# Attention phase: PSUM split into three score banks and three maxima banks, with score hand-offs counted per half unit and the shift stores released piece by piece

A Trainium2 kernel in raw Bass, reviewed for correctness before it was run.

## The reference

~~~python
import numpy as np
import jax
import jax.numpy as jnp
def _softmax(x, axis=-1):
    return jax.nn.softmax(x, axis=axis)
def _gelu(x):
    return jax.nn.gelu(x, approximate=True)
def _silu(x):
    return jax.nn.silu(x)
def _sigmoid(x):
    return jax.nn.sigmoid(x)
def _layernorm(x, axis=-1, eps=1e-05):
    m = jnp.mean(x, axis=axis, keepdims=True)
    v = jnp.var(x, axis=axis, keepdims=True)
    return (x - m) / jnp.sqrt(v + eps)
def _scatter_add(tgt, idx, src, axis=0):
    return tgt.at[idx].add(src)
def _segment_sum(src, seg, n):
    return jax.ops.segment_sum(src, seg, n)
kernel_name = 'mk_seq_preln_d1_jaxref_r4_c9e25c'
def setup_inputs(seed: int=0):
    np.random.seed(seed)
    _w = jnp.asarray
    def _L0_attn_setup():
        import jax, jax.numpy as jnp
        import numpy as np
        B, S, D, H, R = (2, 512, 256, 16, 64)
        HD = D // H
        VOCAB = 2 * R + 1
        key = jax.random.key(seed)
        ks = jax.random.split(key, 7)
        s = 0.02
        return {'x': jax.random.normal(ks[0], (B, S, D), jnp.float32), 'W_qkv': jax.random.normal(ks[1], (D, 3 * D), jnp.float32) * s, 'b_qkv': jnp.zeros((3 * D,), jnp.float32), 'W_out': jax.random.normal(ks[2], (D, D), jnp.float32) * s, 'b_out': jnp.zeros((D,), jnp.float32), 'rel_emb_k': jax.random.normal(ks[3], (VOCAB, HD), jnp.float32) * s, 'rel_emb_v': jax.random.normal(ks[4], (VOCAB, HD), jnp.float32) * s}
    _L0_attn_in = _L0_attn_setup()
    def _L0_ffn_setup():
        import jax, jax.numpy as jnp
        import numpy as np
        BLOCK = 16
        _GRID = jnp.array([0.0, 0.5, 1.0, 1.5, 2.0, 3.0, 4.0, 6.0], dtype=jnp.float32)
        _MID = jnp.array([0.25, 0.75, 1.25, 1.75, 2.5, 3.5, 5.0], dtype=jnp.float32)
        def fp4_quant_dequant(x):
            shape = x.shape
            xb = x.reshape(shape[:-1] + (shape[-1] // BLOCK, BLOCK))
            scale = jnp.max(jnp.abs(xb), axis=-1, keepdims=True) / 6.0
            scale = jnp.maximum(scale, jnp.float32(1e-12))
            xn = xb / scale
            idx = jnp.searchsorted(_MID, jnp.abs(xn))
            q = _GRID[idx] * jnp.sign(xn) * scale
            return q.reshape(shape)
        def fp4_linear(x, w):
            xq = fp4_quant_dequant(x)
            wq = fp4_quant_dequant(w)
            return jnp.einsum('bsk,nk->bsn', xq, wq)
        key = jax.random.key(seed)
        k1, k2, k3, k4 = jax.random.split(key, 4)
        H, I = (256, 704)
        x = jax.random.normal(k1, (4, 1024, H), dtype=jnp.float32)
        w_gate = jax.random.normal(k2, (I, H), dtype=jnp.float32) * 0.02
        w_up = jax.random.normal(k3, (I, H), dtype=jnp.float32) * 0.02
        w_down = jax.random.normal(k4, (H, I), dtype=jnp.float32) * 0.02
        return {'x': x, 'w_gate': w_gate, 'w_up': w_up, 'w_down': w_down}
    _L0_ffn_in = _L0_ffn_setup()
    _d = {'L0_attn_x': _L0_attn_in['x'], 'L0_attn_W_qkv': _L0_attn_in['W_qkv'], 'L0_attn_b_qkv': _L0_attn_in['b_qkv'], 'L0_attn_W_out': _L0_attn_in['W_out'], 'L0_attn_b_out': _L0_attn_in['b_out'], 'L0_attn_rel_emb_k': _L0_attn_in['rel_emb_k'], 'L0_attn_rel_emb_v': _L0_attn_in['rel_emb_v'], 'L0_ffn_w_gate': _L0_ffn_in['w_gate'], 'L0_ffn_w_up': _L0_ffn_in['w_up'], 'L0_ffn_w_down': _L0_ffn_in['w_down']}
    _x0 = _d['L0_attn_x']
    _d['L0_attn_x'] = jax.random.normal(jax.random.fold_in(jax.random.key(seed), 1), (2, 2048, 256), dtype=_x0.dtype)
    del _x0
    return _d
def reference(L0_attn_x, L0_attn_W_qkv, L0_attn_b_qkv, L0_attn_W_out, L0_attn_b_out, L0_attn_rel_emb_k, L0_attn_rel_emb_v, L0_ffn_w_gate, L0_ffn_w_up, L0_ffn_w_down):
    def _L0_attn_ref(x, W_qkv, b_qkv, W_out, b_out, rel_emb_k, rel_emb_v):
        import jax, jax.numpy as jnp
        import numpy as np
        B, S, D, H, R = (2, 512, 256, 16, 64)
        HD = D // H
        VOCAB = 2 * R + 1
        b, s, d = x.shape
        hd = d // H
        idx = jnp.arange(s)
        dist = jnp.clip(idx[None, :] - idx[:, None], -R, R) + R
        pe_k = rel_emb_k[dist]
        pe_v = rel_emb_v[dist]
        qkv = (x @ W_qkv + b_qkv).reshape(b, s, 3, H, hd)
        qkv = jnp.transpose(qkv, (2, 0, 3, 1, 4))
        q, k, v = (qkv[0], qkv[1], qkv[2])
        q = q / jnp.sqrt(jnp.asarray(hd, x.dtype))
        score = jnp.einsum('bhqd,bhkd->bhqk', q, k) + jnp.einsum('bhqd,qkd->bhqk', q, pe_k)
        attn = jax.nn.softmax(score, axis=-1)
        ctx = jnp.einsum('bhqk,bhkd->bhqd', attn, v) + jnp.einsum('bhqk,qkd->bhqd', attn, pe_v)
        ctx = jnp.transpose(ctx, (0, 2, 1, 3)).reshape(b, s, d)
        return ctx @ W_out + b_out
    def _L0_ffn_ref(x, w_gate, w_up, w_down):
        import jax, jax.numpy as jnp
        import numpy as np
        BLOCK = 16
        _GRID = jnp.array([0.0, 0.5, 1.0, 1.5, 2.0, 3.0, 4.0, 6.0], dtype=jnp.float32)
        _MID = jnp.array([0.25, 0.75, 1.25, 1.75, 2.5, 3.5, 5.0], dtype=jnp.float32)
        def fp4_quant_dequant(x):
            shape = x.shape
            xb = x.reshape(shape[:-1] + (shape[-1] // BLOCK, BLOCK))
            scale = jnp.max(jnp.abs(xb), axis=-1, keepdims=True) / 6.0
            scale = jnp.maximum(scale, jnp.float32(1e-12))
            xn = xb / scale
            idx = jnp.searchsorted(_MID, jnp.abs(xn))
            q = _GRID[idx] * jnp.sign(xn) * scale
            return q.reshape(shape)
        def fp4_linear(x, w):
            xq = fp4_quant_dequant(x)
            wq = fp4_quant_dequant(w)
            return jnp.einsum('bsk,nk->bsn', xq, wq)
        gate = fp4_linear(x, w_gate)
        y = fp4_linear(x, w_up)
        h = jax.nn.silu(gate) * y
        return fp4_linear(h, w_down)
    x = L0_attn_x
    x = x + _L0_attn_ref(_layernorm(x, axis=-1), L0_attn_W_qkv, L0_attn_b_qkv, L0_attn_W_out, L0_attn_b_out, L0_attn_rel_emb_k, L0_attn_rel_emb_v)
    x = x + _L0_ffn_ref(_layernorm(x, axis=-1), L0_ffn_w_gate, L0_ffn_w_up, L0_ffn_w_down)
    return x
_drawn_inputs = setup_inputs
def setup_inputs(seed=0):
    import zlib
    import numpy as np
    out = dict(_drawn_inputs(seed))
    spreads = {'L0_attn_b_qkv': (0.0, 0.1), 'L0_attn_b_out': (0.0, 0.1)}
    factors = {'L0_attn_W_qkv': 8.0, 'L0_attn_rel_emb_k': 8.0, 'L0_attn_rel_emb_v': 8.0}
    for name, (base, spread) in spreads.items():
        noise = np.random.default_rng([zlib.crc32(name.encode()), seed]).standard_normal(out[name].shape)
        drawn = base * np.exp(spread * noise) if base else spread * noise
        out[name] = jnp.asarray(drawn.astype(out[name].dtype))
    for name, factor in factors.items():
        out[name] = (out[name] * factor).astype(out[name].dtype)
    return out
~~~

## The kernel before

This version passed the check below.

Parts that the change does not touch are left out, as marked.

~~~python
from contextlib import ExitStack
import numpy as np
import concourse.bass as bass
from concourse import mybir
F32, BF16, I32 = mybir.dt.float32, mybir.dt.bfloat16, mybir.dt.int32
ALU = mybir.AluOpType
ACT = mybir.ActivationFunctionType
AX = mybir.AxisListType
P = 128
B, S, D, H, R = 2, 2048, 256, 16, 64
HD = D // H
FFN = 704
QBLK = 16
HG = 4
NG = H // HG
GRP = B * NG
NQ = 512
QB = S // NQ
CH = NQ // P
KT = S // P
HALF = P // 2
EPS = 1e-5
PART_Q = (0, 0, 1, 0, 2, 1)
PART_K = (0, 1, 0, 2, 0, 1)
NR = len(PART_Q) * HD
NRL, NRH = NR + 3, NR + 6
VC = HD + 2
VWIDE = 32
DREL = 2 * P
SKEW = 3 * P
# ... lines 31 to 34 left out
BF = 1.5 * 2.0 ** 22
def semaphores(nc, ctx, names):
    out = []
    for n in names.split():
        n, _, k = n.partition("*")
        out.append([ctx.enter_context(nc.semaphore(f"{n}{i}")) for i in range(int(k))] if k
                   else ctx.enter_context(nc.semaphore(n)))
# ... lines 42 to 45 left out
class Chain:
    def __init__(self, eng, sem, base=0):
        self.eng, self.sem, self.base, self.n = eng, sem, base, 0
    def mark(self, ins):
        self.n += 1
        ins.then_inc(self.sem, 1)
    def hold(self):
        self.eng.wait_ge(self.sem, self.base + self.n)
    def link(self, ins):
        self.mark(ins)
        self.hold()
def projections(nc, c, x, w_qkv, b_qkv, rel_k, rel_v, dr, io):
    NBLK = S // NQ
    N = B * NBLK
    BANKS = 4
# ... lines 61 to 63 left out
    with ExitStack() as ctx:
        def sb(name, shape, dt=F32):
            return ctx.enter_context(nc.sbuf_tensor(name, shape, dt))
# ... lines 67 to 93 left out
        psT = ctx.enter_context(nc.psum_tensor("psT", [P, 2, NQ], F32))
        psP = ctx.enter_context(nc.psum_tensor("psP", [P, BANKS, NQ], F32))
        psV = ctx.enter_context(nc.psum_tensor("psV", [P, CH, D], F32))
# ... lines 97 to 99 left out
        def _(pool):
# ... lines 101 to 136 left out
            for n in range(N):
# ... lines 138 to 140 left out
                for bank in range(BANKS):
                    third(n, bank)
                    if n in (1, 2):
                        wait_alone(pool, passed, p3_ready, n * BANKS + bank + 1)
                        g.memset(io.keys[NR:NRH, n - 1, bank], 1.0).then_inc(k_keys, 1)
                        wait_alone(pool, passed, k_keys, 4 + (n - 1) * BANKS + bank + 1)
                if n == 3:
                    wait_alone(pool, passed, p3_ready, (n + 1) * BANKS)
                    g.memset(io.keys[NR:NRH, :, :, HALF:P].rearrange("r a h c -> r (a h) c"), 0.0).then_inc(k_keys, 1)
                    wait_alone(pool, passed, k_keys, 5 + 2 * BANKS)
                    g.memset(io.keys[NR:NRL, :, :, HALF:P].rearrange("r a h c -> r (a h) c"), 1.0).then_inc(k_keys, 1)
                    wait_alone(pool, passed, k_keys, 6 + 2 * BANKS)
        @block.sync
        def _(sp):
# ... lines 155 to 178 left out
            for n in range(N):
# ... lines 180 to 188 left out
                if n == 1:
                    sp.wait_ge(k_f, 32)
                    src = bass.AP(dr.rel_v.tensor, dr.rel_v[0:1, :].offset, [[HD, P], [1, P * HD]])
                    sp.dma_start(c.tv[:].rearrange("p y d -> p (y d)"), src).then_inc(k_toe, 16)
                if n in (2, 3):
                    sp.wait_ge(k_parts, 1)
# ... lines 195 to 205 left out
        @block.scalar
        def _(act):
            a = nc.scalar
            def deviation(n):
                act.wait_ge(ln_var, n + 1)
                a.activation(std[:, n % 2], mv[:, n % 2, :, 1], ACT.Sqrt).then_inc(ln_std, 1)
            def turned(n):
                for cc in range(2):
                    act.wait_ge(xt_ready, 2 * n + cc + 1)
                    a.copy(xnT[:, n % 2, cc, :], psT[:, cc, :]).then_inc(xt_copied, 1)
            def first(n, bank):
                act.wait_ge(proj_ready, n * BANKS + bank + 1)
                if n:
                    act.wait_ge(set_out[bank], stores_of(bank, n))
                a.activation(parts[:, bank, 0, :], psP[:, bank, :], ACT.Identity, bias=bias[:, bank:bank + 1]).then_inc(p1_ready, 1)
            def second(n, bank):
                act.wait_ge(res_ready, n * BANKS + bank + 1)
                a.copy(parts[:, bank, 1, :], res[:, bank, :]).then_inc(p2_ready, 1)
            deviation(0)
            turned(0)
            act.wait_ge(b_ready, 2)
            for n in range(N):
                more = n + 1 < N
# ... lines 229 to 241 left out
        def _(dve):
# ... lines 243 to 269 left out
            def values(n):
                b, j = divmod(n, NBLK)
                t0 = b * KT
                for i in range(CH):
                    dve.wait_ge(v_ready, n * (CH // 2) + i // 2 + 1)
                    src = psV[:, i, :].rearrange("p (h d) -> p h d", h=H)
                    if i:
                        v.tensor_copy(vheads[:, t0 + CH * j + i, :, 0:HD], src).then_inc(v_taken, 1)
                    else:
                        v.tensor_copy(vheads[HALF:P, t0 + CH * j, :, 0:HD], src[HALF:P]).then_inc(v_taken, 1)
                        v.tensor_copy(vheads[0:HALF, t0 + CH * (j + 1) % KT, :, 0:HD], src[0:HALF]).then_inc(v_taken, 1)
            def relative_tables():
                dve.wait_ge(k_dma, 16 * 4)
# ... lines 283 to 369 left out
class Dram:
    def __init__(self, nc):
        def d(name, shape, dt=F32):
            return nc.dram_tensor(name, shape, dt).ap()
# ... lines 374 to 378 left out
class Consts:
    def __init__(self, nc, ctx):
        def sb(name, shape, dt=F32):
            return ctx.enter_context(nc.sbuf_tensor(name, shape, dt))
# ... lines 383 to 389 left out
        self.side = sb("side", [P, 2, P])
        self.rel_rows = sb("rel_rows", [NR, DREL], BF16)
STEPS = 16
BAND_STEPS, MIX_STEPS = 2, 3
EDGES = {0: (0, slice(0, HALF), slice(HALF, P), 0), QB - 1: (1, slice(HALF, P), slice(0, HALF), CH - 1)}
MIXED = [
# ... lines 396 to 399 left out
UNITS = 2 * STEPS
VALUE_STEPS = STEPS - BAND_STEPS
LOW_T = KT
KDMAS = 6
APER = 4
APAIRS = HG * CH
ROUND = APAIRS * APER
RSTEP = 4
RUNITS = APAIRS // 4
SEQ = UNITS + RUNITS
PSTEP = 8
ORDER = (
    "SMSMVMSMSMMM", "SMSMMSMMSMMD", "SMSMVMMBSSM", "SMSSMSVM",
    "SMSSMSMVRM", "SMSSMSVRM", "SMSSMSMVRM", "SMSSMSVRM",
    "SMSSMSMVMP", "SMSSMSMVMP", "SMSSMSMVFMP", "SMSSMSMVMP",
    "SMSSMSVMF", "SMSSMSVMT", "SMSSMSVM", "SMSSMSVM",
)
RATE = tuple(x.count("M") for x in ORDER)
ASTEPS = 13
AHEAD = sum(RATE[ASTEPS:])
assert sum(RATE) == ROUND
def place(n, ends=False):
    return n if ends else n + min(max(n // 2 - RSTEP, 0), RUNITS)
def rel_place(k):
    return 2 * (RSTEP + k) + 2 + k
def first_of(it):
    return it * SEQ + RUNITS
def attention(nc, c, dr, io):
    with ExitStack() as ctx:
        def sb(name, shape, dt=F32):
            return ctx.enter_context(nc.sbuf_tensor(name, shape, dt))
        (passed, skew_out, skew_in, edge_zeroed, shift_in, unit_ready,
         unit_done, pv_done, band_read, side_cut, band_mixed,
         m_edge, max_ready, max_taken, m_dve, m_pool, shift_copied, negm_ready, pos_ready, den_ready, rden_ready,
         turn_ready, rel_max, misc_taken,
         shift_ready, ctx_copied,
         norm_ready, ctx_out) = semaphores(
            nc, ctx,
            "passed skew_out skew_in edge_zeroed shift_in*4 unit_ready "
            "unit_done pv_done band_read side_cut band_mixed m_edge max_ready max_taken m_dve m_pool shift_copied negm_ready "
            "pos_ready den_ready rden_ready turn_ready rel_max misc_taken "
            "shift_ready ctx_copied "
            "norm_ready ctx_out")
        keys, qs, vals, keys_in, q_in = io.keys, io.qs, io.vals, io.keys_in, io.q_in
        rel = sb("rel_scores", [P, APAIRS, DREL])
        near = sb("rel_near", [P, APAIRS, 2, P])
        probs = sb("probs", [P, 4, 2, NQ])
        band = sb("band_probs", [P, 2, HG, CH, P])
        relp = sb("rel_products", [P, 2, NQ])
        amax = sb("amax", [P, APAIRS, APER])
        relm = sb("rel_max_of", [P, APAIRS])
        rcol = sb("rden_cols", [P, APAIRS])
        negm = sb("negm", [P, 3, APAIRS])
        shift = sb("shift", [2 * APAIRS, 3, P], BF16)
        sres = sb("shift_res", [2 * APAIRS, 2, P])
        ctxs = sb("ctx_sum", [P, NQ])
        rden = sb("rden", [P, NQ])
        psS = ctx.enter_context(nc.psum_tensor("psS", [P, 4, NQ], F32))
        psA = ctx.enter_context(nc.psum_tensor("psA", [P, 2, NQ], F32))
        psC = ctx.enter_context(nc.psum_tensor("psC", [P, NQ], F32))
        psM = ctx.enter_context(nc.psum_tensor("psM", [P, NQ], F32))
        block = ctx.enter_context(nc.Block())
        def values_of(g, tile, h):
            v0 = ((g // NG * KT + tile % KT) * H + g % NG * HG + h) * VC
            return vals[:, v0:v0 + (HD + 1 if tile > KT else VWIDE)]
        def edges_before(it, g, qb):
            return 2 * g + (1 if qb == 0 else 2)
        @block.sync
        def _(sp):
            def load_keys(g, par, rows):
                io.load_keys(sp, dr, g, par, rows)
            def load_queries(g, qb):
                io.load_queries(sp, dr, g, qb)
            def turn_diagonals(m, turned):
                wait_alone(sp, passed, unit_done, turned)
                sp.dma_start(skew_rows(dr.skew)[:, :, 0:DREL], rel[:]).then_inc(skew_out, 16)
                wait_alone(sp, passed, skew_out, (m + 1) * 16)
                for e in range(2):
                    sp.dma_start(near[:, :, e, :], skew_diagonals(dr.skew, e)).then_inc(skew_in, 16)
            def store_shift(qb):
                for r in range(3):
                    sp.dma_start(qs[NR + r:NRH:3, qb], shift[:, r, :]).then_inc(shift_in[qb], 16)
            def store_context(g, qb):
                wait_alone(sp, passed, norm_ready, g * QB + qb + 2)
                sp.dma_start(ctx_rows(g, qb), rden[:].rearrange("p (i t) -> p i t", i=CH)).then_inc(ctx_out, 16)
            def iteration(g, qb, before=None, last=False):
                it = g * QB + qb
                ends = last and qb == QB - 1
                g1, qb1 = (g + 1, 0) if qb == QB - 1 else (g, qb + 1)
                wait_alone(sp, passed, unit_ready, first_of(it) + 1)
                if not (last and qb >= QB - 2):
                    g2, qb2 = (g, qb + 2) if qb < 2 else (g + 1, qb - 2)
                    load_queries(g2, qb2)
                if qb < 3 and not last:
                    wait_alone(sp, passed, keys_in, (g * KDMAS + KDMAS + 2 * qb) * 16)
                    load_keys(g + 1, (g + 1) % 2, (2 * qb, 2 * qb + 1))
                if before is not None:
                    store_context(before, (qb - 1) % QB)
                if not ends:
                    turn_diagonals(it + 1, first_of(it) + rel_place(RUNITS - 1) + 1 + 2)
                    wait_alone(sp, passed, shift_ready, it + 2)
                    store_shift(qb1)
            def ctx_rows(g, qb):
                b, gg = g // NG, g % NG
                return dr.ctx[bass.ds(b * KT + qb * CH, CH), :, gg, :].rearrange("i p t -> p i t")
            turn_diagonals(0, RUNITS + 2)
            wait_alone(sp, passed, shift_ready, 1)
            store_shift(0)
            iteration(0, 0)
            for g in range(GRP - 1):
                for qb in range(1, QB):
                    iteration(g, qb, g)
                if g < GRP - 2:
                    iteration(g + 1, 0, g)
            for qb in range(QB):
                iteration(GRP - 1, qb, GRP - 1 if qb else GRP - 2, True)
            store_context(GRP - 1, QB - 1)
            wait_alone(sp, passed, ctx_out, 16 * (GRP * QB + 1))
        @block.gpsimd
        def _(pool):
# ... lines 520 to 524 left out
            def cut_shift(m):
                wait_alone(pool, passed, shift_copied, m + 1)
                p = nc.gpsimd
                p.tensor_copy(shift[:, 0, :], sres[:, 0, :]).then_inc(m_pool, 1)
                wait_alone(pool, passed, m_pool, m * 3 + 1)
                p.tensor_sub(sres[:, 1, :], sres[:, 0, :], shift[:, 0, :]).then_inc(m_pool, 1)
                wait_alone(pool, passed, m_pool, m * 3 + 2)
                p.tensor_copy(shift[:, 1, :], sres[:, 1, :]).then_inc(m_pool, 1)
                wait_alone(pool, passed, m_pool, m * 3 + 3)
                p.tensor_sub(shift[:, 2, :], sres[:, 1, :], shift[:, 1, :]).then_inc(shift_ready, 1)
            def mix_band(g, it, qb):
                p = nc.gpsimd
                wait_alone(pool, passed, band_read, it + 1)
                for e in range(2):
                    both = band[:, e].rearrange("p h u q -> p (h u) q")
                    p.tensor_mul(both, both, c.side[:, e, None, :].broadcast_to([P, APAIRS, P])).then_inc(side_cut, 1)
                wait_alone(pool, passed, side_cut, it * 2 + 2)
                if qb in EDGES:
                    e, far, _, u = EDGES[qb]
                    p.memset(band[far, e, :, u, :], 0.0).then_inc(m_edge, 1)
                    wait_alone(pool, passed, m_edge, edges_before(it, g, qb))
                p.tensor_add(band[:, 0].rearrange("p h u q -> p (h u q)"), band[:, 0].rearrange("p h u q -> p (h u q)"),
                             band[:, 1].rearrange("p h u q -> p (h u q)")).then_inc(band_mixed, 1)
            def iteration(g, qb):
                it = g * QB + qb
# ... lines 550 to 557 left out
        def _(pe):
            t = nc.tensor
            def maxima(g, par, qb):
                first = (g * QB + qb) * ROUND
                for n in range(ROUND):
                    pair, k = divmod(n, APER)
                    h, u = divmod(pair, CH)
                    yield first, n, h, u, k, par
            def max_product(qb, item):
                first, n, h, u, k, par = item
                pe.wait_ge(max_taken, first + n + 1)
                c0 = k * NQ
                t.matmul(psA[:, n % 2, :], qs[0:NR, qb, h, u * P:(u + 1) * P], keys[0:NR, par, h, c0:c0 + NQ],
                         start=True, stop=True).then_inc(max_ready, 1)
            def misc_base(it):
                return it * 3 + 1
            def rel_products(m, qb, k, at):
                pe.wait_ge(unit_done, at + 1)
                for i in range(4):
                    bank = psS[:, 2 * (k % 2) + i // 2, :]
                    ins = t.matmul(bank[:, (i % 2) * DREL:(i % 2 + 1) * DREL], qs[0:NR, qb, k, i * P:(i + 1) * P], c.rel_rows[:],
                                   start=True, stop=True, skip_group_check=True)
                ins.then_inc(unit_ready, 1)
            def far_values(g, qb, step, ends=False):
                pe.wait_ge(unit_done, first_of(g * QB + qb) + place(2 * step + 1, ends) + 1 + 2)
                for o, tile, q0, k in pieces(qb, step):
                    for h in range(HG):
                        n = 2 * step + h // 2
                        v = values_of(g, tile, h)
                        ins = t.matmul(psC[32 * h:32 * h + v.shape[1], q0:q0 + k], v,
                                       probs[:, n % 4, h % 2, o:o + k], start=False, stop=False, skip_group_check=True)
                ins.then_inc(pv_done, 1)
            def turn_maxima(m):
                pe.wait_ge(negm_ready, m + 1)
# ... lines 592 to 606 left out
            def iteration(g, par, qb, gp, first=False, last=False):
                it = g * QB + qb
                base = first_of(it)
                ends = last and qb == QB - 1
                g1, par1, qb1 = (g + 1, 1 - par, 0) if qb == QB - 1 else (g, par, qb + 1)
                g2, par2, qb2 = (g, par, qb + 2) if qb < 2 else (g + 1, 1 - par, qb - 2)
                qp = (qb - 1) % QB
                todo = [] if ends else [(qb1, x) for x in maxima(g1, par1, qb1)][AHEAD:]
                ahead = [] if last and qb >= QB - 2 else [(qb2, x) for x in maxima(g2, par2, qb2)][:AHEAD]
                def some(k):
                    for _ in range(min(k, len(todo))):
                        max_product(*todo.pop(0))
                def start_ahead():
                    assert not todo
                    if ahead:
                        todo.extend(ahead)
                        pe.wait_ge(q_in[qb2], (g2 + 1) * 6 * 16)
                        if qb2 == 0:
                            pe.wait_ge(keys_in, (g2 + 1) * KDMAS * 16)
                def unit_free(n):
                    pe.wait_ge(unit_done, base + place(n, ends) + 1)
                def near_half(n, half):
                    e, c2 = divmod(n, 2)
                    if half == 0:
                        unit_free(n)
                    h = 2 * c2 + half
                    bank = psS[:, 2 * (place(n, ends) % 2) + half, :]
                    if n == 0 and half == 0:
                        if qb in EDGES:
                            pe.wait_ge(edge_zeroed, edges_before(it, g, qb))
                        else:
                            pe.wait_ge(skew_in, (it + 1) * 32)
                    for u in range(CH):
                        t.matmul(bank[:, u * P:(u + 1) * P], near[:, h * CH + u, e, :], c.ident[:], start=(u == 0), stop=False,
                                 is_transpose=True, skip_group_check=True)
                    if n == 0 and half == 0:
                        pe.wait_ge(shift_in[qb], (g + 1) * 3 * 16)
                    for u in range(CH):
                        tile = (LOW_T if e == 0 else 1) + CH * qb + u
                        c0, nr = ring_col(tile), rows_of(tile)
                        ins = t.matmul(bank[:, u * P:(u + 1) * P], keys[0:nr, par, h, c0:c0 + P], qs[0:nr, qb, h, u * P:(u + 1) * P],
                                       start=False, stop=(u == CH - 1), skip_group_check=True)
                    if half == 1:
                        ins.then_inc(unit_ready, 1)
                def far_half(n, half):
                    if half == 0:
                        unit_free(n)
                    step = n // 2
                    h = 2 * (n % 2) + half
                    bank = psS[:, 2 * (place(n, ends) % 2) + half, :]
                    for o, tile, q0, k in pieces(qb, step):
                        c0, nr = ring_col(tile), rows_of(tile)
                        ins = t.matmul(bank[:, o:o + k], keys[0:nr, par, h, c0:c0 + P],
                                       qs[0:nr, qb, h, q0:q0 + k], start=True, stop=True, skip_group_check=True)
                    if half == 1:
                        ins.then_inc(unit_ready, 1)
                def band_values():
                    pe.wait_ge(unit_done, base + 2 * BAND_STEPS + 2)
                    pe.wait_ge(ctx_copied, it + 1)
                    for u in range(CH):
                        for e in (1, 0):
                            for h in range(HG):
                                v = values_of(g, (LOW_T if e == 0 else 1) + CH * qb + u, h)
                                ins = t.matmul(psC[32 * h:32 * h + v.shape[1], u * P:(u + 1) * P], v,
                                         band[:, e, h, u, :], start=(u == 0 and e == 1), stop=False, skip_group_check=True)
                    ins.then_inc(band_read, 1)
                def positions(cc, half):
                    if half == 0:
                        pe.wait_ge(misc_taken, misc_base(it) + cc)
                        if cc == 0:
                            pe.wait_ge(norm_ready, it + 1)
                            pe.wait_ge(band_mixed, it + 1)
                    src = band[:, 0].rearrange("p h u (b q) -> p (h u) b q", q=4)
                    for r in range(4 * half, 4 * half + 4):
                        for side in range(2):
                            block = 16 * cc + 2 * r + side
                            y = P - 4 - 4 * block
                            ins = t.matmul(psM[64 * side:64 * side + 64, r * 64:(r + 1) * 64].rearrange("p (x q) -> p x q", q=4),
                                           c.tv[:, y:y + 4, :].rearrange("p y d -> p (y d)"), src[:, :, block, :],
                                           start=True, stop=True, skip_group_check=True)
                    if half == 1:
                        ins.then_inc(pos_ready, 1)
                def fold_positions(cc):
                    pe.wait_ge(misc_taken, misc_base(it) + cc + 1)
                    for side in range(2):
                        for h in range(HG):
                            src = relp[:, cc % 2, :].rearrange("p (h u r q) -> p h u r q", h=HG, u=CH, q=4)[:, h]
                            out = psC[32 * h:32 * h + 32, :].rearrange("p (u c r s q) -> p u c r s q", u=CH, c=2, r=8, s=2)
                            t.matmul(out[:, :, cc, :, side, :], c.fold[:, side, :], src, start=False, stop=False, skip_group_check=True)
# ... lines 696 to 736 left out
            pe.wait_ge(q_in[0], 6 * 16)
            for k in range(RUNITS):
                rel_products(0, 0, k, k)
            for item in maxima(0, 0, 0):
# ... lines 741 to 754 left out
        def _(act):
            a = nc.scalar
            def copy_context(it):
                act.wait_ge(pv_done, (it + 1) * VALUE_STEPS + 2)
                act.wait_ge(norm_ready, it + 1)
                a.copy(ctxs[:], psC[:]).then_inc(ctx_copied, 1)
            def copy_shift(m):
                act.wait_ge(turn_ready, m + 1)
                a.copy(sres[:, 0, :], psM[0:2 * APAIRS, 0:P]).then_inc(shift_copied, 1)
            def copy_rel(m, k, at):
                if k == 0:
                    act.wait_ge(skew_out, m * 16)
                act.wait_ge(rel_max, m * RUNITS)
                act.wait_ge(unit_ready, at + 1)
                a.copy(rel[:, 4 * k:4 * k + 4, :].rearrange("p (b x) r -> p b (x r)", b=2),
                       psS[:, 2 * (k % 2):2 * (k % 2) + 2, :]).then_inc(unit_done, 1)
            def iteration(g, qb, first=False, last=False):
                it = g * QB + qb
                base = first_of(it)
                ends = last and qb == QB - 1
                for n in range(UNITS):
                    if n == 2 * ASTEPS + 2 and not ends:
                        copy_shift(it + 1)
                    if n == 2 and not first:
                        copy_context(it - 1)
                    act.wait_ge(unit_ready, base + place(n, ends) + 1)
                    src = psS[:, 2 * (place(n, ends) % 2):2 * (place(n, ends) % 2) + 2, :]
                    if n < 2 * BAND_STEPS:
                        e, c2 = divmod(n, 2)
                        ins = a.activation(band[:, e, 2 * c2:2 * c2 + 2].rearrange("p h u q -> p h (u q)"), src, ACT.Exp)
                    else:
                        if n % 2 == 0:
                            act.wait_ge(pv_done, it * VALUE_STEPS + n // 2 - BAND_STEPS + 1)
                        ins = a.activation(probs[:, n % 4], src, ACT.Exp)
                    ins.then_inc(unit_done, 1)
                    if n % 2 == 1 and RSTEP <= n // 2 < RSTEP + RUNITS and not ends:
                        k = n // 2 - RSTEP
                        copy_rel(it + 1, k, base + rel_place(k))
                if ends:
                    copy_context(it)
            act.sem_inc(unit_done, 2)
            act.sem_inc(ctx_copied, 1)
            for k in range(RUNITS):
                copy_rel(0, k, k)
            copy_shift(0)
            iteration(0, 0, first=True)
            for g in range(GRP - 1):
                for qb in range(1, QB):
                    iteration(g, qb)
                if g < GRP - 2:
                    iteration(g + 1, 0)
            for qb in range(QB):
                iteration(GRP - 1, qb, last=True)
        @block.vector
        def _(dve):
            v = nc.vector
            def take(first, n):
                dve.wait_ge(max_ready, first + n + 1)
                pair, k = divmod(n, APER)
                v.reduce_max(amax[:, pair, k:k + 1], psA[:, n % 2, :], AX.X).then_inc(max_taken, 1)
            def rel_maxima(m, qb, k, at):
                dve.wait_ge(unit_done, at + 1 + 2)
                v.tensor_reduce(relm[:, CH * k:CH * k + CH], rel[:, CH * k:CH * k + CH, 0:P], AX.X, ALU.max,
                                negate=True).then_inc(rel_max, 1)
            def minus_max(m, g, qb):
                dve.wait_ge(max_taken, (m + 1) * ROUND + 2)
                dve.wait_ge(rel_max, (m + 1) * RUNITS)
                v.tensor_reduce(negm[:, 0, :], amax[:], AX.X, ALU.max, negate=True).then_inc(m_dve, 1)
                v.tensor_copy(negm[:, 2, :], rel[:, :, P - 1]).then_inc(m_dve, 1)
                dve.wait_ge(m_dve, 2 * m + 2)
                v.scalar_tensor_tensor(negm[:, 1, :], relm[:], 0.0, negm[:, 0, :], ALU.min, ALU.add).then_inc(negm_ready, 1)
            def invert(it):
                dve.wait_ge(den_ready, it + 1)
                v.reciprocal(rcol[:], psM[:, 0:APAIRS]).then_inc(misc_taken, 1)
            def normalise(it):
# ... lines 830 to 832 left out
            def iteration(g, qb, first=False, last=False):
                it = g * QB + qb
                base = first_of(it)
                ends = last and qb == QB - 1
                g1, qb1 = (g + 1, 0) if qb == QB - 1 else (g, qb + 1)
                todo = [] if ends else [((it + 1) * ROUND, n) for n in range(AHEAD, ROUND)]
                ahead = [] if last and qb >= QB - 2 else [((it + 2) * ROUND, n) for n in range(AHEAD)]
                def mask_positions(cc):
                    dve.wait_ge(pos_ready, it * 2 + cc + 1)
# ... lines 842 to 844 left out
                for step in range(STEPS):
                    if step == ASTEPS:
                        assert not todo
                        if not ends:
                            minus_max(it + 1, g1, qb1)
                            dve.wait_ge(negm_ready, it + 2)
                        todo.extend(ahead)
                    if step == 2 and not first:
                        invert(it - 1)
                    if step in (PSTEP + 2, PSTEP + 4):
                        mask_positions((step - PSTEP) // 2 - 1)
                    for k in range(RATE[step]):
                        if todo:
                            take(*todo.pop(0))
                        if step == 3 and k == 0 and not first:
                            normalise(it - 1)
                        if RSTEP < step <= RSTEP + RUNITS and k == 2 and not ends:
                            j = step - RSTEP - 1
                            rel_maxima(it + 1, qb1, j, base + rel_place(j))
                if ends:
                    invert(it)
                    normalise(it)
            dve.sem_inc(max_taken, 2)
            dve.sem_inc(misc_taken, 1)
            dve.sem_inc(ctx_out, 16)
            dve.sem_inc(norm_ready, 1)
            for k in range(RUNITS):
                rel_maxima(0, 0, k, k)
            for n in range(ROUND):
                take(0, n)
            minus_max(0, 0, 0)
            dve.wait_ge(negm_ready, 1)
            for n in range(AHEAD):
                take(ROUND, n)
            iteration(0, 0, first=True)
            for g in range(GRP - 1):
# ... lines 881 to 886 left out
def pieces(qb, step):
    t = CH * qb
    if step < BAND_STEPS + MIX_STEPS:
        o = 0
        for j, low, u, k in MIXED[step - BAND_STEPS]:
            yield o, (LOW_T if low else 0) + t + j, u * P, k * P
            o += k * P
    else:
        j = step - BAND_STEPS - MIX_STEPS + 5
        yield 0, t + j, 0, NQ
class HeadData:
    def __init__(self, nc, ctx):
        self.keys = ctx.enter_context(nc.sbuf_tensor("keys", [NRH, 2, HG, S], BF16))
        self.qs = ctx.enter_context(nc.sbuf_tensor("queries", [NRH, QB, HG, NQ], BF16))
        self.vals = ctx.enter_context(nc.sbuf_tensor("vals", [P, B * KT * H * VC + VWIDE - VC], F32))
        self.keys_in, self.q_in = semaphores(nc, ctx, "keys_in q_in*4")
    def load_keys(self, sp, dr, g, par, rows):
        for r in rows:
            p = PART_K[r]
# ... lines 906 to 916 left out
FT = -(-FFN // P)
FLAST = FFN - (FT - 1) * P
GU = FFN // 2
TINY = 1e-12
# ... lines 921 to 934 left out
def ffn(nc, c, x, b_qkv, rel_v, w_out, b_out, w_gate, w_up, w_down, dr, out):
    NT = B * S // P
    with ExitStack() as ctx:
        def sb(name, shape, dt=F32):
            return ctx.enter_context(nc.sbuf_tensor(name, shape, dt))
# ... lines 940 to 971 left out
        psO = ctx.enter_context(nc.psum_tensor("psO", [P, NQ], F32))
        psD = ctx.enter_context(nc.psum_tensor("psD", [P, NQ], F32))
        psG = ctx.enter_context(nc.psum_tensor("psG", [P, 4, NQ], F32))
        psH = ctx.enter_context(nc.psum_tensor("psH", [P, 2, NQ], F32))
# ... lines 976 to 978 left out
        DVE_ORDER = "HXHXHXHXHHHXXHXXHXXXXXXXXHY"
# ... lines 980 to 1074 left out
        @block.scalar
        def _(act):
            a = nc.scalar
            def deviation(m, k):
                act.wait_ge(var_ready, m + 1)
                a.activation(sd[:, k, 0:1], mv[:, k, 1:2], ACT.Sqrt).then_inc(std_ready, 1)
            def turned_x(m, k):
                act.wait_ge(xT_ready, m + 1)
                a.copy(xqT[:, k].rearrange("p c t -> p (c t)"), psH[:, 1, D:2 * D]).then_inc(xT_copied, 1)
            def turned_h(m, k):
                act.wait_ge(hT_ready, m + 1)
                a.copy(hqT[:, k, 0:4].rearrange("p c t -> p (c t)"), psH[:, 0, :])
                a.copy(hqT[:, k, 4], psH[:, 1, 0:P])
                a.copy(hqT[0:FLAST, k, 5], psH[0:FLAST, 1, P:2 * P]).then_inc(hT_copied, 1)
            def gated(m, k):
                act.wait_ge(gu_ready, m + 1)
                a.activation(sg[:, k].rearrange("p (h w) -> p h w", h=2), psG[:, 0:2, 0:GU], ACT.Silu).then_inc(silu_ready, 1)
            def step(n, r, left, some):
# ... lines 1093 to 1108 left out
        def _(dve):
            v = nc.vector
            X_LINKS, H_LINKS = 13, 8
# ... lines 1112 to 1213 left out
def ffn_weights(nc, c, b_qkv, rel_v, w_out, b_out, w_gate, w_up, w_down, wgu, wd, wo):
    KD = D // P
    with ExitStack() as ctx:
        def sb(name, shape, dt=F32):
            return ctx.enter_context(nc.sbuf_tensor(name, shape, dt))
# ... lines 1219 to 1229 left out
        psW = [ctx.enter_context(nc.psum_tensor(f"psW{i}", [P, KD, 2, NQ], F32)) for i in range(2)]
        block = ctx.enter_context(nc.Block())
        srcs = [w_gate, w_up, w_down]
        WHOLE = (FT - 1) * P
# ... lines 1234 to 1327 left out
        @block.scalar
        def _(act):
            a = nc.scalar
            for i in range(2):
                for k in range(KD):
                    act.wait_ge(w_T, i * KD + k + 1)
                    a.copy(wgu[:, k, i * FFN:i * FFN + NQ], psW[i][:, k, 0, :])
                    a.copy(wgu[:, k, i * FFN + NQ:(i + 1) * FFN], psW[i][:, k, 1, 0:FFN - NQ]).then_inc(w_copied, 1)
            for j in range(FT // 2):
                act.wait_ge(w_T, 2 * KD + j + 1)
                src = psW[0][:, j // 2, j % 2, :].rearrange("p (f d) -> p f d", f=2)
                if j < FT // 2 - 1:
                    a.copy(wd[:, 2 * j:2 * j + 2, :], src).then_inc(w_copied, 1)
                else:
                    a.copy(wd[:, 2 * j, :], src[:, 0])
                    a.copy(wd[0:FLAST, 2 * j + 1, :], src[0:FLAST, 1]).then_inc(w_copied, 1)
def transformer_layer(nc, x, w_qkv, b_qkv, w_out, b_out, rel_k, rel_v, w_gate, w_up, w_down, out):
    dr = Dram(nc)
# ... lines 1346 to 1349 left out
_INS = ["L0_attn_x", "L0_attn_W_qkv", "L0_attn_b_qkv", "L0_attn_W_out", "L0_attn_b_out", "L0_attn_rel_emb_k",
        "L0_attn_rel_emb_v", "L0_ffn_w_gate", "L0_ffn_w_up", "L0_ffn_w_down"]
def kernel(**inputs):
# ... lines 1353 to 1358 left out
    for name in _INS:
        a = _np.ascontiguousarray(inputs[name])
        arrays[f"in_{name}"] = a
        args.append(nc.dram_tensor(f"in_{name}", a.shape, _mybir.dt.from_np(a.dtype), kind="ExternalInput").ap())
    args.append(nc.dram_tensor("out_0", (B, S, D), F32, kind="ExternalOutput").ap())
# ... lines 1364 to 1367 left out
~~~

## The change

The attention phase divides eight PSUM banks among scores, running maxima, context and miscellaneous work. The change takes one bank from the scores and gives it to the maxima, so TensorE can run three maxima products ahead of VectorE instead of two. To live with three score banks, TensorE and ScalarE hand over single banks: `unit_ready` and `unit_done` now count halves, and the bank is the running half number modulo `SBANKS`. The three pieces of the softmax shift are also stored as each one is cut, rather than after the last.

~~~diff
--- before.py
+++ after.py
@@ -415,8 +415,9 @@
     "SMSSMSVMF", "SMSSMSVMT", "SMSSMSVM", "SMSSMSVM",
 )
 RATE = tuple(x.count("M") for x in ORDER)
 ASTEPS = 13
+SBANKS, ABANKS = 3, 3
 AHEAD = sum(RATE[ASTEPS:])
 assert sum(RATE) == ROUND
 def place(n, ends=False):
     return n if ends else n + min(max(n // 2 - RSTEP, 0), RUNITS)
@@ -453,10 +454,10 @@
         shift = sb("shift", [2 * APAIRS, 3, P], BF16)
         sres = sb("shift_res", [2 * APAIRS, 2, P])
         ctxs = sb("ctx_sum", [P, NQ])
         rden = sb("rden", [P, NQ])
-        psS = ctx.enter_context(nc.psum_tensor("psS", [P, 4, NQ], F32))
-        psA = ctx.enter_context(nc.psum_tensor("psA", [P, 2, NQ], F32))
+        psS = ctx.enter_context(nc.psum_tensor("psS", [P, SBANKS, NQ], F32))
+        psA = ctx.enter_context(nc.psum_tensor("psA", [P, ABANKS, NQ], F32))
         psC = ctx.enter_context(nc.psum_tensor("psC", [P, NQ], F32))
         psM = ctx.enter_context(nc.psum_tensor("psM", [P, NQ], F32))
         block = ctx.enter_context(nc.Block())
         def values_of(g, tile, h):
@@ -470,24 +471,25 @@
                 io.load_keys(sp, dr, g, par, rows)
             def load_queries(g, qb):
                 io.load_queries(sp, dr, g, qb)
             def turn_diagonals(m, turned):
-                wait_alone(sp, passed, unit_done, turned)
+                wait_alone(sp, passed, unit_done, 2 * turned + SBANKS)
                 sp.dma_start(skew_rows(dr.skew)[:, :, 0:DREL], rel[:]).then_inc(skew_out, 16)
                 wait_alone(sp, passed, skew_out, (m + 1) * 16)
                 for e in range(2):
                     sp.dma_start(near[:, :, e, :], skew_diagonals(dr.skew, e)).then_inc(skew_in, 16)
-            def store_shift(qb):
-                for r in range(3):
+            def store_shift(m, qb):
+                for r, (cut, count) in enumerate(((m_pool, 3 * m + 1), (m_pool, 3 * m + 3), (shift_ready, m + 1))):
+                    wait_alone(sp, passed, cut, count)
                     sp.dma_start(qs[NR + r:NRH:3, qb], shift[:, r, :]).then_inc(shift_in[qb], 16)
             def store_context(g, qb):
                 wait_alone(sp, passed, norm_ready, g * QB + qb + 2)
                 sp.dma_start(ctx_rows(g, qb), rden[:].rearrange("p (i t) -> p i t", i=CH)).then_inc(ctx_out, 16)
             def iteration(g, qb, before=None, last=False):
                 it = g * QB + qb
                 ends = last and qb == QB - 1
                 g1, qb1 = (g + 1, 0) if qb == QB - 1 else (g, qb + 1)
-                wait_alone(sp, passed, unit_ready, first_of(it) + 1)
+                wait_alone(sp, passed, unit_ready, 2 * first_of(it) + 2)
                 if not (last and qb >= QB - 2):
                     g2, qb2 = (g, qb + 2) if qb < 2 else (g + 1, qb - 2)
                     load_queries(g2, qb2)
                 if qb < 3 and not last:
@@ -495,17 +497,15 @@
                     load_keys(g + 1, (g + 1) % 2, (2 * qb, 2 * qb + 1))
                 if before is not None:
                     store_context(before, (qb - 1) % QB)
                 if not ends:
-                    turn_diagonals(it + 1, first_of(it) + rel_place(RUNITS - 1) + 1 + 2)
-                    wait_alone(sp, passed, shift_ready, it + 2)
-                    store_shift(qb1)
+                    turn_diagonals(it + 1, first_of(it) + rel_place(RUNITS - 1) + 1)
+                    store_shift(it + 1, qb1)
             def ctx_rows(g, qb):
                 b, gg = g // NG, g % NG
                 return dr.ctx[bass.ds(b * KT + qb * CH, CH), :, gg, :].rearrange("i p t -> p i t")
-            turn_diagonals(0, RUNITS + 2)
-            wait_alone(sp, passed, shift_ready, 1)
-            store_shift(0)
+            turn_diagonals(0, RUNITS)
+            store_shift(0, 0)
             iteration(0, 0)
             for g in range(GRP - 1):
                 for qb in range(1, QB):
                     iteration(g, qb, g)
@@ -566,21 +566,23 @@
             def max_product(qb, item):
                 first, n, h, u, k, par = item
                 pe.wait_ge(max_taken, first + n + 1)
                 c0 = k * NQ
-                t.matmul(psA[:, n % 2, :], qs[0:NR, qb, h, u * P:(u + 1) * P], keys[0:NR, par, h, c0:c0 + NQ],
+                t.matmul(psA[:, n % ABANKS, :], qs[0:NR, qb, h, u * P:(u + 1) * P], keys[0:NR, par, h, c0:c0 + NQ],
                          start=True, stop=True).then_inc(max_ready, 1)
             def misc_base(it):
                 return it * 3 + 1
             def rel_products(m, qb, k, at):
-                pe.wait_ge(unit_done, at + 1)
                 for i in range(4):
-                    bank = psS[:, 2 * (k % 2) + i // 2, :]
+                    if i % 2 == 0:
+                        pe.wait_ge(unit_done, 2 * at + i // 2 + 1)
+                    bank = psS[:, (2 * at + i // 2) % SBANKS, :]
                     ins = t.matmul(bank[:, (i % 2) * DREL:(i % 2 + 1) * DREL], qs[0:NR, qb, k, i * P:(i + 1) * P], c.rel_rows[:],
                                    start=True, stop=True, skip_group_check=True)
-                ins.then_inc(unit_ready, 1)
+                    if i % 2:
+                        ins.then_inc(unit_ready, 1)
             def far_values(g, qb, step, ends=False):
-                pe.wait_ge(unit_done, first_of(g * QB + qb) + place(2 * step + 1, ends) + 1 + 2)
+                pe.wait_ge(unit_done, 2 * (first_of(g * QB + qb) + place(2 * step + 1, ends) + 1) + SBANKS)
                 for o, tile, q0, k in pieces(qb, step):
                     for h in range(HG):
                         n = 2 * step + h // 2
                         v = values_of(g, tile, h)
@@ -622,16 +624,15 @@
                         todo.extend(ahead)
                         pe.wait_ge(q_in[qb2], (g2 + 1) * 6 * 16)
                         if qb2 == 0:
                             pe.wait_ge(keys_in, (g2 + 1) * KDMAS * 16)
-                def unit_free(n):
-                    pe.wait_ge(unit_done, base + place(n, ends) + 1)
+                def half_free(n, half):
+                    pe.wait_ge(unit_done, 2 * (base + place(n, ends)) + half + 1)
                 def near_half(n, half):
                     e, c2 = divmod(n, 2)
-                    if half == 0:
-                        unit_free(n)
+                    half_free(n, half)
                     h = 2 * c2 + half
-                    bank = psS[:, 2 * (place(n, ends) % 2) + half, :]
+                    bank = psS[:, (2 * (base + place(n, ends)) + half) % SBANKS, :]
                     if n == 0 and half == 0:
                         if qb in EDGES:
                             pe.wait_ge(edge_zeroed, edges_before(it, g, qb))
                         else:
@@ -645,24 +646,21 @@
                         tile = (LOW_T if e == 0 else 1) + CH * qb + u
                         c0, nr = ring_col(tile), rows_of(tile)
                         ins = t.matmul(bank[:, u * P:(u + 1) * P], keys[0:nr, par, h, c0:c0 + P], qs[0:nr, qb, h, u * P:(u + 1) * P],
                                        start=False, stop=(u == CH - 1), skip_group_check=True)
-                    if half == 1:
-                        ins.then_inc(unit_ready, 1)
+                    ins.then_inc(unit_ready, 1)
                 def far_half(n, half):
-                    if half == 0:
-                        unit_free(n)
+                    half_free(n, half)
                     step = n // 2
                     h = 2 * (n % 2) + half
-                    bank = psS[:, 2 * (place(n, ends) % 2) + half, :]
+                    bank = psS[:, (2 * (base + place(n, ends)) + half) % SBANKS, :]
                     for o, tile, q0, k in pieces(qb, step):
                         c0, nr = ring_col(tile), rows_of(tile)
                         ins = t.matmul(bank[:, o:o + k], keys[0:nr, par, h, c0:c0 + P],
                                        qs[0:nr, qb, h, q0:q0 + k], start=True, stop=True, skip_group_check=True)
-                    if half == 1:
-                        ins.then_inc(unit_ready, 1)
+                    ins.then_inc(unit_ready, 1)
                 def band_values():
-                    pe.wait_ge(unit_done, base + 2 * BAND_STEPS + 2)
+                    pe.wait_ge(unit_done, 2 * (base + 2 * BAND_STEPS) + SBANKS)
                     pe.wait_ge(ctx_copied, it + 1)
                     for u in range(CH):
                         for e in (1, 0):
                             for h in range(HG):
@@ -764,11 +762,12 @@
             def copy_rel(m, k, at):
                 if k == 0:
                     act.wait_ge(skew_out, m * 16)
                 act.wait_ge(rel_max, m * RUNITS)
-                act.wait_ge(unit_ready, at + 1)
-                a.copy(rel[:, 4 * k:4 * k + 4, :].rearrange("p (b x) r -> p b (x r)", b=2),
-                       psS[:, 2 * (k % 2):2 * (k % 2) + 2, :]).then_inc(unit_done, 1)
+                for half in range(2):
+                    act.wait_ge(unit_ready, 2 * at + half + 1)
+                    x = 4 * k + 2 * half
+                    a.copy(rel[:, x:x + 2, :].rearrange("p x r -> p (x r)"), psS[:, (2 * at + half) % SBANKS, :]).then_inc(unit_done, 1)
             def iteration(g, qb, first=False, last=False):
                 it = g * QB + qb
                 base = first_of(it)
                 ends = last and qb == QB - 1
@@ -776,24 +775,25 @@
                     if n == 2 * ASTEPS + 2 and not ends:
                         copy_shift(it + 1)
                     if n == 2 and not first:
                         copy_context(it - 1)
-                    act.wait_ge(unit_ready, base + place(n, ends) + 1)
-                    src = psS[:, 2 * (place(n, ends) % 2):2 * (place(n, ends) % 2) + 2, :]
-                    if n < 2 * BAND_STEPS:
-                        e, c2 = divmod(n, 2)
-                        ins = a.activation(band[:, e, 2 * c2:2 * c2 + 2].rearrange("p h u q -> p h (u q)"), src, ACT.Exp)
-                    else:
-                        if n % 2 == 0:
-                            act.wait_ge(pv_done, it * VALUE_STEPS + n // 2 - BAND_STEPS + 1)
-                        ins = a.activation(probs[:, n % 4], src, ACT.Exp)
-                    ins.then_inc(unit_done, 1)
+                    for half in range(2):
+                        act.wait_ge(unit_ready, 2 * (base + place(n, ends)) + half + 1)
+                        src = psS[:, (2 * (base + place(n, ends)) + half) % SBANKS, :]
+                        if n < 2 * BAND_STEPS:
+                            e, c2 = divmod(n, 2)
+                            ins = a.activation(band[:, e, 2 * c2 + half].rearrange("p u q -> p (u q)"), src, ACT.Exp)
+                        else:
+                            if n % 2 == 0 and half == 0:
+                                act.wait_ge(pv_done, it * VALUE_STEPS + n // 2 - BAND_STEPS + 1)
+                            ins = a.activation(probs[:, n % 4, half], src, ACT.Exp)
+                        ins.then_inc(unit_done, 1)
                     if n % 2 == 1 and RSTEP <= n // 2 < RSTEP + RUNITS and not ends:
                         k = n // 2 - RSTEP
                         copy_rel(it + 1, k, base + rel_place(k))
                 if ends:
                     copy_context(it)
-            act.sem_inc(unit_done, 2)
+            act.sem_inc(unit_done, SBANKS)
             act.sem_inc(ctx_copied, 1)
             for k in range(RUNITS):
                 copy_rel(0, k, k)
             copy_shift(0)
@@ -810,15 +810,15 @@
             v = nc.vector
             def take(first, n):
                 dve.wait_ge(max_ready, first + n + 1)
                 pair, k = divmod(n, APER)
-                v.reduce_max(amax[:, pair, k:k + 1], psA[:, n % 2, :], AX.X).then_inc(max_taken, 1)
+                v.reduce_max(amax[:, pair, k:k + 1], psA[:, n % ABANKS, :], AX.X).then_inc(max_taken, 1)
             def rel_maxima(m, qb, k, at):
-                dve.wait_ge(unit_done, at + 1 + 2)
+                dve.wait_ge(unit_done, 2 * (at + 1) + SBANKS)
                 v.tensor_reduce(relm[:, CH * k:CH * k + CH], rel[:, CH * k:CH * k + CH, 0:P], AX.X, ALU.max,
                                 negate=True).then_inc(rel_max, 1)
             def minus_max(m, g, qb):
-                dve.wait_ge(max_taken, (m + 1) * ROUND + 2)
+                dve.wait_ge(max_taken, (m + 1) * ROUND + ABANKS)
                 dve.wait_ge(rel_max, (m + 1) * RUNITS)
                 v.tensor_reduce(negm[:, 0, :], amax[:], AX.X, ALU.max, negate=True).then_inc(m_dve, 1)
                 v.tensor_copy(negm[:, 2, :], rel[:, :, P - 1]).then_inc(m_dve, 1)
                 dve.wait_ge(m_dve, 2 * m + 2)
@@ -863,9 +863,9 @@
                             rel_maxima(it + 1, qb1, j, base + rel_place(j))
                 if ends:
                     invert(it)
                     normalise(it)
-            dve.sem_inc(max_taken, 2)
+            dve.sem_inc(max_taken, ABANKS)
             dve.sem_inc(misc_taken, 1)
             dve.sem_inc(ctx_out, 16)
             dve.sem_inc(norm_ready, 1)
             for k in range(RUNITS):
~~~

## The check

The check is the build for the chip, then a run in the instruction-level simulator with its race detector on. The run must end, and the outputs must be finite and agree with the reference within bounds. The ways it can end:

A. it passes
B. a data race: two accesses to the same memory (SBUF, PSUM or DRAM) that nothing orders, a PSUM bank conflict among them
C. a semaphore race: a wait that different increments can meet, or an increment or clear that is not ordered with a wait and can change what the wait sees
D. deadlock or hang: instructions wait on each other for ever, whether the build finds the cycle, the simulator stops, or the run times out
E. NaN or inf turns up in an output or on the way
F. wrong values: finite, but they differ from the reference by more than the check allows
G. a read of memory that was never written or still holds another tile's data, or an access out of bounds
H. the build refuses the kernel: no space, an operand or instruction that the hardware rules do not allow, or a check of the builder such as low-precision accumulation
I. the chip stops the program with an error

## The review, before the run

**PSUM space.** `psS` 3, `psA` 3, `psC` 1 and `psM` 1 make eight banks, which fits exactly.

**psS ring.** The half number is H = 2·(base + place) + half, and the bank is H % 3. TensorE waits `unit_done` ≥ H + 1. With the seed `act.sem_inc(unit_done, SBANKS)`, that means half H−3, the last user of the bank, has been read. Both sides use the global number: `rel_products`, `near_half`, `far_half`, `copy_rel` and the Exp loop agree. A round has 72 halves, and the prologue's eight are part of the numbering, so nothing restarts. Safe.

**Readers of unit_done.** `far_values`, `band_values`, `rel_maxima` and `turn_diagonals` wait for 2·(unit + 1) + 3, or its equal. That is both halves of the unit plus the seed. The SP wait on `unit_ready`, `2 * first_of(it) + 2`, matches the old count doubled. Safe.

**Deadlock from the shallower ring.** The new requirement is that half 1 of a unit needs half 0 of the unit before.
- At unit 3, ScalarE must first pass `copy_context`. That needs the previous round's value products; the V in step 0 appears to issue the last of them.
- At unit 29 it must pass `copy_shift`, whose T stands at the end of step 13, earlier on TensorE.
- The `pv_done` wait at even units needs values from two steps back. The V of the preceding step supplies these if V lags one step, but the dispatch code is not shown. This leaves a small risk.

**store_shift.** `cut_shift` raises `m_pool` to 3m+1 after piece 0 and to 3m+3 after piece 1, and `shift_ready` covers piece 2. The counts match. Reuse of `shift` still follows TensorE's wait for all three `shift_in` DMAs. Safe.

**psA ring: the least trustworthy place.** TensorE writes `psA[:, n % ABANKS, :]` and VectorE reads `psA[:, n % ABANKS, :]`. Here `n` is the index inside a round (`for n in range(ROUND)`), while the wait uses the global number: `pe.wait_ge(max_taken, first + n + 1)`. With two banks this was sound because 64 % 2 = 0. Now 64 % 3 = 1, so the ring does not close at the end of a round. Item 63 uses bank 0, and item 0 of the next round uses bank 0 again.

Take iteration 0. The last item of round 1 is global 127, in bank 0. The first item of round 2 is global 128, also in bank 0. Its wait is `max_taken` ≥ 129. With the seed of 3, that is met after 126 takes, so through global 125. Takes 126 and 127 may still be outstanding. TensorE may therefore overwrite bank 0 before or while VectorE reduces item 127 from it.

Another ordering could hide this, so each candidate was checked.
- Item 63 is the last M of step 12, and item 0 is the first M of step 13.
- Between them stands F, whose `misc_taken` wait is met by `mask_positions(1)`. VectorE runs that at the start of step 12, before takes 61 to 63.
- The S of step 13 waits only on ScalarE's `unit_done`.
- `start_ahead` waits on the `q_in` and `keys_in` loads, which do not follow take 63.
- `turn_maxima`, which does depend on all takes through `negm_ready`, comes only at the end of step 13, after three of the new products.
- `minus_max` holds back VectorE, not TensorE.

Nothing orders the write after the read. Items 1 and 2 are safe: banks 1 and 2 were last used by items 61 and 62, and their waits cover those takes.

This is an unordered TensorE write and VectorE read of one bank. The Trainium skill's PSUM page treats two engines on one bank and quadrant at once as a collision that software must prevent. The numeric harm might be small, since the maximum only shifts a normalised softmax, so the race detector should report before any comparison.

**Shapes.** The Exp and copy operands are now [128, 512] on both sides. Safe.

Chances: A 3%, B 90%, C 1%, D 3%, E 0.5%, F 1.5%, G 0.5%, H 0.3%, I 0.2%.

Forecast: B

## The result

The version failed with a data race.

~~~text
PsumBankConflict: PSUM bank conflict (core 0): DVE READ(psA) and the earlier PE WRITE(psA) both use PSUM bank 3, partitions 0-31, and nothing orders them: the earlier instruction is PE instruction #289 and engine DVE is only synchronized with PE instructions through #288. Two engines may not access one 2048-byte PSUM bank within the same 32-partition quadrant at the same time, reads included and whether or not their bytes overlap (here partitions 0-127 on PE and 0-127 on DVE): the bank is one single-ported RAM per partition and the hardware does not arbitrate. On trn2 the NEFF runs to completion and NRT reports TRAINIUM_NC_ERROR_TYPE_PSUM_COLLISION (NRT_EXEC_COMPLETED_WITH_ERR, code 1004), a colliding read can return corrupted data and a colliding Activation or DVE write is mostly dropped; measured for every pairing of a PE write, an Activation read or write and a DVE read or write in one block, clean across quadrants and across banks. Order the two with a semaphore wait, or put them on different banks. (neuron-cc's scheduler fences such pairs, in a pass concourse does not run; Tile serializes the accesses to each PSUM bank.)
Prior Instruction I-3120 :  PE Matmult wait:S[max_taken]>=65 out=[dt.float32@psA_set:[[1536, 128], [1, 512]]] in=[dt.bfloat16@keys_set:[[16384, 96], [1, 512]], dt.bfloat16@queries_set+2048:[[8192, 96], [1, 128]]] start_tensor_calc=True stop_tensor_calc=True tile_size=(128, 128) tile_position=(0, 0)  update:S[max_ready]++1
Current Instruction I-25933 : DVE TensorReduce wait:S[max_ready]>=64 out=[dt.float32@amax_set+63:[[64, 128], [1, 1]]] in=[dt.float32@psA_set:[[1536, 128], [1, 512]]] op=AluOpType.max axis=AxisListType.X  update:S[max_taken]++1
~~~

## The repair

A later version passed the same check. Against the failing version:

~~~diff
--- before.py
+++ after.py
@@ -561,19 +561,19 @@
                 first = (g * QB + qb) * ROUND
                 for n in range(ROUND):
                     pair, k = divmod(n, APER)
                     h, u = divmod(pair, CH)
                     yield first, n, h, u, k, par
             def max_product(qb, item):
                 first, n, h, u, k, par = item
                 pe.wait_ge(max_taken, first + n + 1)
                 c0 = k * NQ
-                t.matmul(psA[:, n % ABANKS, :], qs[0:NR, qb, h, u * P:(u + 1) * P], keys[0:NR, par, h, c0:c0 + NQ],
+                t.matmul(psA[:, (first + n) % ABANKS, :], qs[0:NR, qb, h, u * P:(u + 1) * P], keys[0:NR, par, h, c0:c0 + NQ],
                          start=True, stop=True).then_inc(max_ready, 1)
             def misc_base(it):
                 return it * 3 + 1
             def rel_products(m, qb, k, at):
                 for i in range(4):
                     if i % 2 == 0:
                         pe.wait_ge(unit_done, 2 * at + i // 2 + 1)
                     bank = psS[:, (2 * at + i // 2) % SBANKS, :]
                     ins = t.matmul(bank[:, (i % 2) * DREL:(i % 2 + 1) * DREL], qs[0:NR, qb, k, i * P:(i + 1) * P], c.rel_rows[:],
@@ -805,19 +805,19 @@
                     iteration(g + 1, 0)
             for qb in range(QB):
                 iteration(GRP - 1, qb, last=True)
         @block.vector
         def _(dve):
             v = nc.vector
             def take(first, n):
                 dve.wait_ge(max_ready, first + n + 1)
                 pair, k = divmod(n, APER)
-                v.reduce_max(amax[:, pair, k:k + 1], psA[:, n % ABANKS, :], AX.X).then_inc(max_taken, 1)
+                v.reduce_max(amax[:, pair, k:k + 1], psA[:, (first + n) % ABANKS, :], AX.X).then_inc(max_taken, 1)
             def rel_maxima(m, qb, k, at):
                 dve.wait_ge(unit_done, 2 * (at + 1) + SBANKS)
                 v.tensor_reduce(relm[:, CH * k:CH * k + CH], rel[:, CH * k:CH * k + CH, 0:P], AX.X, ALU.max,
                                 negate=True).then_inc(rel_max, 1)
             def minus_max(m, g, qb):
                 dve.wait_ge(max_taken, (m + 1) * ROUND + ABANKS)
                 dve.wait_ge(rel_max, (m + 1) * RUNITS)
                 v.tensor_reduce(negm[:, 0, :], amax[:], AX.X, ALU.max, negate=True).then_inc(m_dve, 1)
                 v.tensor_copy(negm[:, 2, :], rel[:, :, P - 1]).then_inc(m_dve, 1)
~~~

## Which parts matter

Each of these was run through the same check:

- only the part of the repair at lines 570 to 570 (from `t.matmul(psA[:, n % ABANKS, :], qs[0:NR, qb, h, u * P:(u + 1) * P], ke`) of the failing version: failed with a data race, as before
- only the part of the repair at lines 814 to 814 (from `v.reduce_max(amax[:, pair, k:k + 1], psA[:, n % ABANKS, :], AX.X).then`) of the failing version: failed with a data race, as before

## Why

The fault is a ring of three banks indexed by a number that restarts every round, while the wait that protects it counts without restarting. TensorE writes `psA[:, n % ABANKS, :]` and VectorE reads `psA[:, n % ABANKS, :]`, where `n` comes from `for n in range(ROUND)`. The guard is `pe.wait_ge(max_taken, first + n + 1)`, with `first` equal to 64 times the round.

With G = first + n and the seed `dve.sem_inc(max_taken, ABANKS)`, the wait guarantees the takes through item G−3. By itself it is therefore right only if no item between G−3 and G used the bank of item G. From n = 3 on, item G reuses the bank of item G−3, so that holds.

At the start of the next round it does not hold, because 64 % 3 = 1. Item 63 lies in bank 63 % 3 = 0, and the next item, n = 0, lies in bank 0 again. With two banks, 64 % 2 = 0, so `n % 2` equalled G % 2 and the same code was sound.

The tool message can be counted out.
- The PE Matmult waits `S[max_taken]>=65`, so G = 64: the first item of the second round. It writes `psA_set` at offset 0, bank 0 of `psA`. This is PSUM bank 3, which fits `psS` taking three banks before it.
- The DVE TensorReduce waits `S[max_ready]>=64` and writes `amax_set+63`, so it is take 63, the last of the first round. It also reads `psA_set` at offset 0.
- A count of 65 with a seed of 3 means 62 takes done, through item 61. Take 63 is not covered.
- In the printed code only `max_product` raises `max_ready`, so the 64th increment is item 63's matmul. That fits DVE being "only synchronized with PE instructions through #288" while the write is #289.

The message calls the write the earlier of the two, and both name the same 512 columns from offset 0, so they share bytes as well as a bank.

Under this wait, only n = 0 of each later round is exposed. Item n = 1 waits for takes through item 62, and its bank was last used by item 61. Item n = 2 waits for takes through item 63, and its bank was last used by item 62. From n = 3 on, the ring is consistent within the round.

The repair uses `(first + n) % ABANKS` on both engines. From G = 3 on, item G then reuses the bank of item G−3, which is exactly what the unchanged wait covers. This is a cure, not a silencing: the ring and its guard now use the same number.

The runs of parts show that both lines are needed. With only the write repaired, the engines name different banks in the second round. TensorE would put item 64 in bank 1, VectorE would read it from bank 0, and item 66 may overwrite bank 0 after take 63. With only the read repaired, item 64 still goes to bank 0, where take 63 reads. Both runs failed with a data race; their messages are not shown, so these two accounts are arithmetic.

The repaired version keeps the half-unit counts of `unit_ready` and `unit_done`, the `SBANKS` ring, the new seeds and the piecewise `store_shift`, and it passes. None of them had to change for the pass.

The evidence does not settle whether later round boundaries would also be reported, nor how far the output would have moved.

## On a chip

It could do harm on a chip: the Trainium skill's PSUM page states that two engines on one bank and quadrant at once raise a collision error, the run completing with status 1004, and that a colliding read can return wrong data. Even without an exact overlap in time, VectorE could reduce the next round's product in place of item 63's, as the code shows. How much the output would change is not shown; in the printed code that maximum feeds the softmax shift.

## The review in hindsight

The review was right in both letter and cause. The deciding step was comparing the bank index with the wait and testing whether the ring closes: "Now 64 % 3 = 1, so the ring does not close at the end of a round." It then put the seed into the wait and found which takes were not guaranteed, and it looked for any other ordering before settling on a race.

It also treated the two rings separately, seeing that `psS` uses the global half number while `psA` does not. The repair brings `psA` to that same form.

One narrow point: it worked the example at the boundary of rounds 1 and 2 ("Item 63 is the last M of step 12, and item 0 is the first M of step 13"). The tool stopped one boundary earlier, between rounds 0 and 1. VectorE's start-up code shows that boundary, with `take(0, n)` for the whole round before `take(ROUND, n)`. TensorE's matching lines are partly left out. The arithmetic is the same, with 64 and 63 in place of 128 and 127.

## What to carry to other kernels

When the depth of a ring changes, check that the number that picks the slot and the number in the wait are the same running count. Where the wait counts on across rounds, is seeded with the full depth and is the only ordering, an index that restarts every round works only while the round length is a multiple of the depth: 64 items fit two banks but not three.

Change the slot formula on the producer and the consumer together; here either one alone still raced.
